# A change to a kernel

A Trainium2 kernel in Tile. Each change is traced through the code before it is run; then its result is given, and at the end why.

## The inputs

From the reference program:

~~~python
kernel_name = 'mk_vit_tower_d1_tok_img256_e98e00'
~~~

The reference program's inputs, by name, type and shape:

~~~text
x: float32 [4, 64, 512, 64]
L0_tok_W: float32 [256, 1152]
L0_attn_Wq: float32 [256, 256]
L0_attn_bq: float32 [256]
L0_attn_Wk: float32 [256, 256]
L0_attn_bk: float32 [256]
L0_attn_Wv: float32 [256, 256]
L0_attn_bv: float32 [256]
L0_attn_decay: float32 [256]
L0_attn_ln1_g: float32 [256]
L0_attn_ln1_b: float32 [256]
L0_attn_W1: float32 [1024, 256]
L0_attn_b1: float32 [1024]
L0_attn_W2: float32 [256, 1024]
L0_attn_b2: float32 [256]
L0_attn_ln2_g: float32 [256]
L0_attn_ln2_b: float32 [256]
L0_ffn_router_w: float32 [8, 256]
L0_ffn_w1: float32 [8, 256, 256]
L0_ffn_b1: float32 [8, 256]
L0_ffn_w2: float32 [8, 256, 256]
L0_ffn_b2: float32 [8, 256]
~~~

## The kernel

This version passes the check below.

~~~python
from contextlib import ExitStack
from itertools import zip_longest
import numpy as np
import concourse.bass as bass
import concourse.tile as tile
from concourse import mybir
from concourse.bass import ts
from concourse.masks import make_identity
from concourse._compat import with_exitstack
F32 = mybir.dt.float32
I32 = mybir.dt.int32
U16 = mybir.dt.uint16
AF = mybir.ActivationFunctionType
ALU = mybir.AluOpType
AX = mybir.AxisListType
P = 128
PATCH, STRIDE = 16, 8
NF = PATCH // 2 + 1
EPS = 1e-5
TERMS = list(range(NF)) + [NF + f for f in range(1, NF - 1)]
BQ, BK, BV, DEC, G1, B1, G2, B2, MB1, EB1 = 0, 2, 4, 6, 8, 10, 12, 14, 16, 24
@with_exitstack
def vit_tower_kernel(
    ctx: ExitStack,
    tc: tile.TileContext,
    x: bass.AP,
    coef: bass.AP,
    wtok: bass.AP,
    wqkv: bass.AP,
    vecs: bass.AP,
    w1: bass.AP,
    w2: bass.AP,
    mb2: bass.AP,
    rw: bass.AP,
    wex: bass.AP,
    route_c: bass.AP,
    out: bass.AP,
):
    nc = tc.nc
    B, NBLK, _, XW = x.shape
    D = wtok.shape[1]
    C = P // 2
    H = w1.shape[1]
    E = rw.shape[1]
    KD, KH = D // P, H // P
    J = STRIDE // 2
    TT = 4
    BLK = TT * P
    U = TT // 2
    NV = 8
    NQ = XW // (J * NV) // TT
    NT = len(TERMS)
    S = 2 * P
    NW = wex.shape[1]
    NB = B * NBLK
    NTOK = NB * BLK
    RW = D + 4
    FIRST, DIFF, SECOND, NUMBER = D, D + 1, D + 2, D + 3
    NS = NB - 1
    PERB = 2 * BLK // S
    FULL = [max(0, PERB * n - (E - 1)) for n in range(NS)]
    FULL.append(PERB * NS + E - 1)
    REG = NTOK + S
    SPARE = E - 1
    ROWS = E * REG + SPARE * S
    KMAX = FULL[NS] - FULL[NS - 1]
    const = ctx.enter_context(tc.tile_pool(name="const", bufs=1))
    early = ExitStack()
    emb = early.enter_context(tc.tile_pool(name="emb", bufs=1, side="right"))
    xpool = early.enter_context(tc.tile_pool(name="xp", bufs=1, side="right"))
    def load_x(i):
        xb = xpool.tile([P, XW], F32, name="xb")
        nc.sync.dma_start(out=xb, in_=x[i // NBLK, i % NBLK])
        return xb
    wu = emb.tile([P, 5, J, D], F32)
    with tc.tile_pool(name="prep", bufs=1) as prep:
        cf = prep.tile([P, 8, NT], F32)
        nc.sync.dma_start(out=cf, in_=coef)
        wf = prep.tile([P, NT, D], F32)
        wv = wtok.rearrange("(r c) d -> c r d", c=C)
        for h in range(2):
            rows = slice(h * C, (h + 1) * C)
            nc.sync.dma_start(out=wf[rows, 0:NF, :], in_=wv[:, 0:NF, :])
            nc.sync.dma_start(out=wf[rows, NF:NT, :], in_=wv[:, NF + 1 : 2 * NF - 1, :])
        xs = {0: load_x(0)}
        freq = list(range(NF)) + list(range(1, NF - 1))
        for odd in range(2):
            terms = [r for r in range(NT) if freq[r] % 2 == odd]
            for j in range(J):
                to = wu[:, 1 + odd, j, :]
                for r in terms:
                    if r == terms[0]:
                        nc.vector.tensor_scalar(to, wf[:, r, :], cf[:, j, r : r + 1], None, ALU.mult)
                    else:
                        nc.vector.scalar_tensor_tensor(to, wf[:, r, :], cf[:, j, r : r + 1], to, ALU.mult, ALU.add)
        nc.vector.scalar_tensor_tensor(wu[:, 3], wu[:, 1], 3.0, wu[:, 2], ALU.mult, ALU.subtract)
        nc.vector.tensor_tensor(wu[:, 0], wu[:, 1], wu[:, 2], ALU.add)
        nc.vector.tensor_tensor(wu[:, 4], wu[:, 1], wu[:, 2], ALU.subtract)
    vec = const.tile([P, vecs.shape[1]], F32)
    nc.sync.dma_start(out=vec, in_=vecs)
    wqkv_sb = const.tile([P, 3, KD, D], F32)
    nc.sync.dma_start(out=wqkv_sb, in_=wqkv.rearrange("w (k p) d -> p w k d", p=P))
    w1_sb = const.tile([P, KD, H], F32)
    nc.sync.dma_start(out=w1_sb, in_=w1.rearrange("(k p) h -> p k h", p=P))
    w2_sb = const.tile([P, KH, D], F32)
    nc.sync.dma_start(out=w2_sb, in_=w2.rearrange("(k p) d -> p k d", p=P))
    rw_sb = const.tile([P, KD, E], F32)
    nc.sync.dma_start(out=rw_sb, in_=rw.rearrange("(k p) e -> p k e", p=P))
    mb2_sb = const.tile([P, D], F32)
    nc.sync.dma_start(out=mb2_sb, in_=mb2.partition_broadcast(P))
    rc = const.tile([P, 2, P], F32)
    nc.sync.dma_start(out=rc, in_=route_c)
    ident = const.tile([P, P], F32)
    make_identity(nc, ident)
    mhalf = const.tile([P, 2, TT], F32)
    nc.gpsimd.memset(mhalf, -0.5)
    key0 = const.tile([P, TT, E], F32)
    for e in range(E):
        nc.gpsimd.memset(key0[:, :, e : e + 1], float(E - e))
    tile_f = const.tile([1, KMAX], F32)
    nc.gpsimd.iota(tile_f, pattern=[[1, KMAX]], base=0, channel_multiplier=0, allow_small_or_imprecise_dtypes=True)
    ones_e = const.tile([1, E], F32)
    nc.gpsimd.memset(ones_e, 1.0)
    euler = const.tile([P, TT], F32)
    nc.gpsimd.memset(euler, float(np.e))
    first = const.tile([P, E + 1], F32)
    for e in range(E + 1):
        nc.gpsimd.memset(first[:, e : e + 1], float(e * REG))
    cnt = const.tile([P, E], F32)
    nc.gpsimd.tensor_copy(cnt, first[:, :E])
    taken = const.tile([1, E], F32)
    nc.gpsimd.memset(taken, 0.0)
    none = const.tile([P, 2, RW], F32)
    nc.gpsimd.memset(none, 0.0)
    nc.gpsimd.iota(
        none[:, :, NUMBER : NUMBER + 1].bitcast(I32), pattern=[[1, 2]], base=NTOK, channel_multiplier=2
    )
    dram = ctx.enter_context(tc.tile_pool(name="dram", bufs=1, space=bass.MemoryType.DRAM))
    one = ctx.enter_context(tc.tile_pool(name="one", bufs=1))
    two = ctx.enter_context(tc.tile_pool(name="two", bufs=2))
    three = ctx.enter_context(tc.tile_pool(name="three", bufs=3))
    four = ctx.enter_context(tc.tile_pool(name="four", bufs=4))
    six = ctx.enter_context(tc.tile_pool(name="six", bufs=6))
    five = ctx.enter_context(tc.tile_pool(name="five", bufs=5))
    twelve = ctx.enter_context(tc.tile_pool(name="twelve", bufs=12))
    small = ctx.enter_context(tc.tile_pool(name="small", bufs=2))
    p_mm = ctx.enter_context(tc.tile_pool(name="p_mm", bufs=4, space=bass.MemoryType.PSUM))
    p_tm = ctx.enter_context(tc.tile_pool(name="p_tm", bufs=3, space=bass.MemoryType.PSUM))
    p_sm = ctx.enter_context(tc.tile_pool(name="p_sm", bufs=1, space=bass.MemoryType.PSUM))
    def fold(w, g, b, to):
        n, M = w.shape[1], w.shape[3] // P
        ps = p_sm.tile([P, n * M], F32, name="sm")
        for i in range(n):
            for m in range(M):
                for k in range(KD):
                    nc.tensor.matmul(
                        ps[:, i * M + m : i * M + m + 1],
                        lhsT=w[:, i, k, ts(m, P)],
                        rhs=vec[:, b + k : b + k + 1],
                        start=k == 0,
                        stop=k == KD - 1,
                    )
        nc.vector.tensor_tensor(vec[:, to : to + n * M], vec[:, to : to + n * M], ps, ALU.add)
        for k in range(KD):
            nc.scalar.mul(w[:, :, k, :], w[:, :, k, :], vec[:, g + k : g + k + 1])
    class Norm:
        def __init__(self):
            self.st = small.tile([P, TT, 6], F32, name="st")
            self.mv = small.tile([P, TT, 2], F32, name="mv")
        def stats(self, src, t):
            nc.vector.bn_stats(self.st[:, t, :], src[:, t, :])
            nc.vector.bn_aggr(self.mv[:, t, :], self.st[:, t, :])
        def factors_here(self):
            self.rstd = small.tile([P, 1, TT], F32, name="rstd1")
            y, var, t = self.rstd[:, 0, :], self.mv[:, :, 1], self.st[:, :, 0]
            bits = y.bitcast(I32)
            nc.vector.tensor_scalar(var, var, EPS, None, ALU.add)
            nc.vector.tensor_scalar(bits, var.bitcast(I32), 1, None, ALU.arith_shift_right)
            nc.vector.tensor_scalar(bits, bits, -1.0, float(0x5F375A00), ALU.mult, ALU.add)
            for _ in range(3):
                nc.vector.tensor_tensor(t, y, y, ALU.mult)
                nc.vector.scalar_tensor_tensor(t, t, -0.5, var, ALU.mult, ALU.mult)
                nc.vector.scalar_tensor_tensor(y, t, 1.5, y, ALU.add, ALU.mult)
        def factors(self, twice=False):
            n = 2 if twice else 1
            self.rstd = small.tile([P, n, TT], F32, name=f"rstd{n}")
            nc.gpsimd.tensor_scalar(self.rstd[:, 0, :], self.mv[:, :, 1], EPS, None, ALU.add)
            if twice:
                nc.gpsimd.tensor_scalar(
                    self.rstd[:, 1, :], self.mv[:, :, 1], 1.0 + EPS, EPS * EPS, ALU.mult, ALU.add
                )
            nc.gpsimd.tensor_tensor(self.rstd, self.rstd, mhalf[:, 0:n, :], ALU.pow)
        def apply(self, dst, src, i=0):
            for t in range(TT):
                nc.vector.tensor_scalar(
                    dst[:, t, :D],
                    src[:, t, :],
                    self.mv[:, t, 0:1],
                    self.rstd[:, i, t : t + 1],
                    ALU.subtract,
                    ALU.mult,
                )
    def to_features(dst, src):
        for k in range(KD):
            ps = p_mm.tile([P, BLK], F32, name="mm")
            for t in range(TT):
                nc.tensor.transpose(ps[:, ts(t, P)], src[:, t, ts(k, P)], ident)
            nc.scalar.copy(dst[:, k, :], ps)
    def halves(a):
        return [a.bitcast(U16)[:, :, i : 2 * D : 2] for i in (1, 0)]
    class Turn:
        def split(self, src):
            planes = one.tile([P, TT, 2 * D], U16, name="planes")
            for i, half in enumerate(halves(src)):
                nc.scalar.copy(planes[:, :, i * D : (i + 1) * D], half)
            self.start([planes.rearrange("p t d -> p (t d)")])
        def start(self, planes):
            self.turned = one.tile([P, TT, 2, KD, P], U16, name="turned")
            n = TT // len(planes)
            for j, plane in enumerate(planes):
                to = self.turned[:, j * n : (j + 1) * n]
                nc.sync.dma_start(out=to.rearrange("p t i k q -> p (t i k) q"), in_=plane, transpose=True)
        def join(self, dst, copy):
            for k in range(KD):
                to = dst[:, k, :].bitcast(U16).rearrange("p (t q i) -> p i t q", t=TT, i=2)
                for i in range(2):
                    copy(to[:, 1 - i], self.turned[:, :, i, k, :])
    def feature_mm(w, rhs, m):
        ps = p_mm.tile([P, BLK], F32, name="mm")
        for k in range(KD):
            nc.tensor.matmul(ps, lhsT=w[:, k, ts(m, P)], rhs=rhs[:, k, :], start=k == 0, stop=k == KD - 1)
        return ps
    def rows_of(i):
        return out[ts(i, BLK), :].rearrange("(q t) d -> q t d", q=P)
    carry = const.tile([P, KD], F32)
    class Block:
        def __init__(self, i):
            self.i = i
        def differences(self, xb):
            w = J * NV
            s0 = xb[:, : w * (NQ + 1)].rearrange("p (w n) -> p w n", n=NQ + 1)
            s1, s2, s3 = [
                xb[:, w * (NQ * r + 1) : w * (NQ * (r + 1) + 1)].rearrange("p (w n) -> p w n", n=NQ)
                for r in range(1, TT)
            ]
            self.xv = emb.tile([P, 5, w, NQ], F32, name="xv")
            v = [self.xv[:, i] for i in range(5)]
            def more(to, a, by, b):
                nc.vector.scalar_tensor_tensor(to, a, by, b, ALU.mult, ALU.add)
            def less(to, a, b):
                nc.vector.tensor_tensor(to, a, b, ALU.subtract)
            less(v[1], s3, s2)
            less(v[2], s2, s1)
            more(v[2], v[2], -2.0, v[1])
            more(v[1], s1, -2.0, v[1])
            less(v[3], s3, s1)
            less(v[0], s0[:, :, :NQ], s2)
            more(v[0], v[0], 2.0, v[3])
            less(v[4], s0[:, :, 1:], s2)
            more(v[4], v[3], -2.0, v[4])
        def embed(self):
            xv = self.xv.rearrange("p i (j w) n -> p i j (w n)", j=J)
            self.h = three.tile([P, TT, D], F32, name="h")
            h = [self.h[:, t, :] for t in range(TT)]
            def products(which):
                ps = p_tm.tile([P, 2, D], F32, name="tm")
                for n, i in enumerate(which):
                    for j in range(J):
                        nc.tensor.matmul(
                            ps[:, n, :], lhsT=xv[:, i, j, :], rhs=wu[:, i, j, :], start=j == 0, stop=j == J - 1
                        )
                return ps
            def scaled(to, a, by, b, op):
                nc.vector.scalar_tensor_tensor(to, a, by, b, ALU.mult, op)
            ab = emb.tile([P, 2, D], F32, name="ab")
            nc.scalar.copy(ab, products((1, 2)))
            a, b = ab[:, 0, :], ab[:, 1, :]
            p, q = h[0], h[3]
            scaled(p, b, 1.0 / 3, a, ALU.add)
            scaled(q, b, -1.0 / 3, a, ALU.add)
            yield
            ps = products((3, 0))
            c, m0 = ps[:, 0, :], ps[:, 1, :]
            norm = Norm()
            scaled(h[2], c, 2.0 / 3, p, ALU.subtract)
            scaled(h[1], c, 1.0 / 3, q, ALU.subtract)
            scaled(h[0], m0, 0.5, p, ALU.subtract)
            scaled(h[0], c, 1.0 / 6, h[0], ALU.add)
            scaled(h[3], c, 4.0 / 3, q, ALU.subtract)
            for t in range(TT - 1):
                norm.stats(self.h, t)
            yield
            nc.vector.tensor_tensor(h[3], products((4,))[:, 0, :], h[3], ALU.add)
            norm.stats(self.h, TT - 1)
            norm.factors(twice=True)
            yield
            self.z = one.tile([P, TT, D], F32, name="z")
            self.zz = one.tile([P, TT, D], F32, name="zz")
            norm.apply(self.zz, self.h, 1)
            norm.apply(self.z, self.h, 0)
        def split1(self):
            self.turn = Turn()
            self.turn.split(self.zz)
        def features1(self):
            self.hT = two.tile([P, KD, BLK], F32, name="hT")
            if self.i == 0:
                to_features(self.hT, self.zz)
                return
            self.turn.join(self.hT, nc.vector.tensor_copy)
        def retention(self, m):
            if m == 0:
                self.kv = one.tile([P, KD, BLK], F32, name="kv")
                self.ret = one.tile([P, KD, BLK], F32, name="ret")
            ks = two.tile([P, BLK], F32, name="ks")
            at = slice(m, m + 1)
            def tiles_order(a):
                return a.rearrange("p (r w) -> p w r", r=TT)
            def own_order(a):
                return a.rearrange("p (w r) -> p w r", r=TT)
            pk = feature_mm(wqkv_sb[:, 1], self.hT, m)
            nc.scalar.activation(own_order(ks), tiles_order(pk), AF.Identity, bias=vec[:, BK + m : BK + m + 1])
            pv = feature_mm(wqkv_sb[:, 2], self.hT, m)
            nc.vector.scalar_tensor_tensor(
                own_order(self.kv[:, m, :]),
                tiles_order(pv),
                vec[:, BV + m : BV + m + 1],
                own_order(ks),
                ALU.add,
                ALU.mult,
            )
            nc.vector.tensor_tensor_scan(
                ks,
                vec[:, DEC + m : DEC + m + 1].to_broadcast([P, BLK]),
                self.kv[:, m, :],
                0.0 if self.i % NBLK == 0 else carry[:, at],
                ALU.mult,
                ALU.add,
            )
            nc.vector.tensor_copy(carry[:, at], ks[:, BLK - 1 : BLK])
            pq = feature_mm(wqkv_sb[:, 0], self.hT, m)
            nc.vector.scalar_tensor_tensor(
                tiles_order(self.ret[:, m, :]),
                tiles_order(pq),
                vec[:, BQ + m : BQ + m + 1],
                own_order(ks),
                ALU.add,
                ALU.mult,
            )
        def residual(self):
            norm = Norm()
            for u in range(U):
                ps = p_tm.tile([P, 2, D], F32, name="tm")
                for i in range(2):
                    for k in range(KD):
                        nc.tensor.transpose(
                            ps[:, i, ts(k, P)], self.ret[:, k, ts(2 * u + i, P)], ident
                        )
                nc.vector.tensor_tensor(self.z[:, ts(u, 2), :], ps, self.z[:, ts(u, 2), :], ALU.add)
                for i in range(2):
                    norm.stats(self.z, 2 * u + i)
            norm.factors_here()
            self.zz = one.tile([P, TT, D], F32, name="zz")
            norm.apply(self.zz, self.z)
        def sum_up(self):
            nc.vector.tensor_tensor(self.h, self.h, self.z, ALU.add)
            nc.vector.tensor_tensor(self.h, self.h, mb2_sb.unsqueeze(1).to_broadcast([P, TT, D]), ALU.add)
        def split2(self):
            self.turn = Turn()
            self.turn.split(self.zz)
        def features2(self):
            self.hT = two.tile([P, KD, BLK], F32, name="hT")
            if self.i in (0, NS):
                to_features(self.hT, self.zz)
                return
            self.turn.join(self.hT, nc.scalar.copy)
        def mlp_in(self, m):
            if m == 0:
                self.aT = one.tile([P, KH, BLK], F32, name="aT")
            ps = feature_mm(w1_sb, self.hT, m)
            nc.scalar.activation(self.aT[:, m, :], ps, AF.Relu, bias=vec[:, MB1 + m : MB1 + m + 1])
        def mlp_out(self, u):
            if u == 0:
                self.norm = Norm()
            ps = p_tm.tile([P, 2, D], F32, name="tm")
            for i in range(2):
                for k in range(KH):
                    nc.tensor.matmul(
                        ps[:, i, :],
                        lhsT=self.aT[:, k, ts(u * 2 + i, P)],
                        rhs=w2_sb[:, k, :],
                        start=k == 0,
                        stop=k == KH - 1,
                    )
            nc.vector.tensor_tensor(self.h[:, ts(u, 2), :], ps, self.h[:, ts(u, 2), :], ALU.add)
            for i in range(2):
                self.norm.stats(self.h, u * 2 + i)
            if u == U - 1:
                self.norm.factors_here() if self.i >= NS - 1 else self.norm.factors()
                self.tok = one.tile([P, TT, D], F32, name="tok")
                self.norm.apply(self.tok, self.h)
                if self.i == NS:
                    nc.vector.tensor_tensor(self.h, self.h, self.tok, ALU.add)
                    return
                mean, rstd = self.norm.mv[:, :, 0], self.norm.rstd[:, 0, :]
                self.by = small.tile([P, 2, TT], F32, name="by")
                nc.vector.tensor_scalar(self.by[:, 0, :], rstd, 1.0, None, ALU.add)
                nc.vector.scalar_tensor_tensor(self.by[:, 1, :], mean, -1.0, rstd, ALU.mult, ALU.mult)
        def store(self):
            by = self.by
            for t in range(TT):
                nc.scalar.activation(
                    self.h[:, t, :],
                    self.h[:, t, :],
                    AF.Identity,
                    bias=by[:, 1, t : t + 1],
                    scale=by[:, 0, t : t + 1],
                )
            self.stored = nc.sync.dma_start(out=rows_of(self.i), in_=self.h)
            unordered("sums", self.stored, ())
        def rows(self):
            self.row = two.tile([P, TT, RW], I32, name="row")
            for i, half in enumerate(halves(self.tok)):
                nc.scalar.copy(self.row.bitcast(U16)[:, :, i * D : (i + 1) * D], half)
            nc.gpsimd.iota(
                self.row[:, :, NUMBER : NUMBER + 1],
                pattern=[[1, TT]],
                base=self.i * BLK,
                channel_multiplier=TT,
            )
        def turn3(self):
            self.turn = Turn()
            self.turn.start([self.row.bitcast(U16)[:, t, : 2 * D] for t in range(TT)])
        def join3(self):
            self.tokT = one.tile([P, KD, BLK], F32, name="tokT")
            self.turn.join(self.tokT, nc.vector.tensor_copy)
        def features3(self):
            self.tokT = one.tile([P, KD, BLK], F32, name="tokT")
            to_features(self.tokT, self.tok)
        def logits(self, t):
            if t == 0:
                self.lg = p_sm.tile([P, TT, E], F32, name="sm")
            for k in range(KD):
                nc.tensor.matmul(
                    self.lg[:, t, :],
                    lhsT=self.tokT[:, k, ts(t, P)],
                    rhs=rw_sb[:, k, :],
                    start=k == 0,
                    stop=k == KD - 1,
                )
        def choose(self):
            ps = self.lg
            shape = [P, TT, E]
            def wide(a):
                return a.unsqueeze(2).to_broadcast(shape)
            lg = small.tile(shape, F32, name="lg")
            top = small.tile([P, TT], F32, name="top")
            if self.i == NS:
                first_key = small.tile([P, TT], F32, name="first_key")
            else:
                first_key = self.row.bitcast(F32)[:, :, FIRST]
            nc.vector.tensor_copy(lg, ps)
            nc.vector.tensor_reduce(top, lg, AX.X, ALU.max)
            nc.vector.tensor_tensor(lg, lg, wide(top), ALU.subtract)
            key = small.tile(shape, F32, name="key")
            self.oh = oh = small.tile([P, 2, TT, E], F32, name="oh")
            nc.vector.scalar_tensor_tensor(key, lg, 0.0, key0, ALU.is_equal, ALU.mult)
            nc.vector.tensor_reduce(first_key, key, AX.X, ALU.max)
            nc.vector.tensor_tensor(oh[:, 0], key, wide(first_key), ALU.is_equal)
            nc.vector.scalar_tensor_tensor(lg, oh[:, 0], -3.0e38, lg, ALU.mult, ALU.add)
            second = small.tile([P, TT], F32, name="second")
            nc.vector.tensor_reduce(second, lg, AX.X, ALU.max)
            nc.vector.tensor_tensor(key, lg, wide(second), ALU.is_equal)
            nc.vector.tensor_tensor(key, key, key0, ALU.mult)
            nc.vector.tensor_reduce(top, key, AX.X, ALU.max)
            nc.vector.tensor_tensor(oh[:, 1], key, wide(top), ALU.is_equal)
            self.both = small.tile(shape, F32, name="both")
            nc.vector.tensor_tensor(self.both, oh[:, 0], oh[:, 1], ALU.add)
            self.ex = small.tile([P, TT], F32, name="ex")
            nc.gpsimd.tensor_tensor(self.ex, euler, second, ALU.pow)
        def weights(self, diff, second):
            share = small.tile([P, TT], F32, name="share")
            nc.vector.tensor_scalar(share, self.ex, 1.0, None, ALU.add)
            nc.vector.reciprocal(share, share)
            nc.vector.tensor_tensor(second, share, self.ex, ALU.mult)
            nc.vector.tensor_tensor(diff, share, second, ALU.subtract)
        def combine(self):
            diff = small.tile([P, TT], F32, name="diff")
            second = small.tile([P, TT], F32, name="second")
            self.weights(diff, second)
            shape = [P, TT, E]
            self.share = self.both
            nc.vector.tensor_tensor(self.share, self.both, second.unsqueeze(2).to_broadcast(shape), ALU.mult)
            first = self.oh[:, 0]
            nc.vector.tensor_tensor(first, first, diff.unsqueeze(2).to_broadcast(shape), ALU.mult)
            nc.vector.tensor_tensor(self.share, self.share, first, ALU.add)
        def place(self):
            oh = self.oh
            ps = p_sm.tile([P, 2, TT, E], F32, name="sm")
            for i in range(2):
                nc.tensor.matmul(ps[:, i], lhsT=rc[:, i, :], rhs=self.both, start=True, stop=True)
            before = small.tile([P, TT, E], F32, name="before")
            nc.vector.tensor_copy(before[:, 0, :], cnt)
            for t in range(TT):
                upto = cnt if t == TT - 1 else before[:, t + 1, :]
                nc.vector.tensor_tensor(upto, ps[:, 1, t, :], before[:, t, :], ALU.add)
            nc.vector.tensor_tensor(before, ps[:, 0], before, ALU.add)
            nc.vector.tensor_tensor(oh, oh, before.unsqueeze(1).to_broadcast([P, 2, TT, E]), ALU.mult)
            to = small.tile([P, 2, TT], I32, name="to")
            rowf = small.tile([P, 2, TT], F32, name="rowf")
            nc.vector.tensor_reduce(rowf, oh, AX.X, ALU.add)
            nc.vector.tensor_copy(to, rowf)
            self.weights(self.row.bitcast(F32)[:, :, DIFF], self.row.bitcast(F32)[:, :, SECOND])
            writes = []
            for t in range(TT):
                for c in range(2):
                    write = nc.gpsimd.indirect_dma_start(
                        out=xbuf,
                        out_offset=bass.IndirectOffsetOnAxis(ap=to[:, c, t : t + 1], axis=0),
                        in_=self.row[:, t, :],
                        in_offset=None,
                    )
                    unordered("rows", write, ())
                    writes.append(write)
            if self.i == 0:
                spare = xbuf[E * REG :, :].rearrange("(i p c) d -> p i (c d)", i=SPARE, p=P)
                zeros = none.rearrange("p c d -> p (c d)").unsqueeze(1).to_broadcast([P, SPARE, 2 * RW])
                write = nc.sync.dma_start(out=spare, in_=zeros.bitcast(I32))
                unordered("rows", write, ())
                writes.append(write)
                write = nc.sync.dma_start(
                    out=out[NTOK:, :].rearrange("(p c) d -> p c d", p=P), in_=none[:, :, :D]
                )
                unordered("sums", write, ())
            return writes
        def pads(self, writes):
            ends = small.tile([1, E], I32, name="ends")
            nc.vector.tensor_copy(ends, cnt[0:1, :])
            for e in range(E):
                end = nc.sync.value_load(ends[:, e : e + 1], min_val=e * REG, max_val=e * REG + NTOK)
                pad = xbuf[bass.ds(end, S), :].rearrange("(p c) d -> p c d", p=P)
                write = nc.sync.dma_start(out=pad, in_=none.bitcast(I32))
                unordered("rows", write, ())
                writes.append(write)
    def after(what, others):
        for other in others:
            tc.add_manual_dep(
                what.ins,
                other.ins.name,
                mybir.DependencyInfo(mybir.DependencyClass.Sync, mybir.DependencyReason.DATA),
                reason="rows",
            )
    def unordered(name, what, others):
        tc.declare_no_dep(what.ins, group=name, keep=[o.ins for o in others], reason="rows of their own")
        after(what, others)
        tc.add_to_no_dep_group(name, what.ins)
    xbuf = dram.tile([ROWS, RW], I32, name="xbuf")
    def take(n, block, writes):
        k = FULL[n] - FULL[n - 1]
        if not k:
            return
        full = small.tile([1, E], F32, name="full")
        nc.vector.tensor_tensor(full, cnt[0:1, :], first[0:1, :E], ALU.subtract)
        if n == NS:
            nc.vector.tensor_scalar(full, full, float(S - 1), None, ALU.add)
        whole = small.tile([1, E], I32, name="whole")
        nc.vector.tensor_copy(whole, full)
        nc.vector.tensor_scalar(whole, whole, S.bit_length() - 1, None, ALU.arith_shift_right)
        nc.vector.tensor_copy(full, whole)
        nc.vector.tensor_tensor(full, full, taken, ALU.subtract)
        upto = small.tile([1, E + 1], F32, name="upto")
        nc.vector.memset(upto[:, 0:1], 0.0)
        nc.vector.tensor_tensor_scan(upto[:, 1:], ones_e, full, 0.0, ALU.mult, ALU.add)
        base = small.tile([1, E + 1], F32, name="base")
        nc.vector.tensor_tensor(base[:, :E], taken, upto[:, :E], ALU.subtract)
        nc.vector.tensor_scalar(base[:, E:], upto[:, E:], -1.0, None, ALU.mult)
        nc.vector.scalar_tensor_tensor(base, base, float(S), first[0:1, :], ALU.mult, ALU.add)
        step = small.tile([1, E], F32, name="step")
        nc.vector.tensor_tensor(step, base[:, 1:], base[:, :E], ALU.subtract)
        shape = [1, k, E]
        past = small.tile([1, KMAX, E], F32, name="past")[:, :k, :]
        nc.vector.tensor_tensor(
            past,
            tile_f[:, :k].unsqueeze(2).to_broadcast(shape),
            upto[:, 1:].unsqueeze(1).to_broadcast(shape),
            ALU.is_ge,
        )
        table_f = small.tile([1, 2, KMAX], F32, name="table_f")[:, :, :k]
        nc.vector.tensor_reduce(table_f[:, 0, :], past, AX.X, ALU.add)
        nc.vector.tensor_tensor(past, past, step.unsqueeze(1).to_broadcast(shape), ALU.mult)
        nc.vector.tensor_reduce(table_f[:, 1, :], past, AX.X, ALU.add)
        nc.vector.scalar_tensor_tensor(
            table_f[:, 1, :], tile_f[:, :k], float(S), table_f[:, 1, :], ALU.mult, ALU.add
        )
        table = four.tile([1, 3, KMAX], I32, name="table")[:, :, :k]
        nc.vector.tensor_scalar(table[:, 0, :], table_f[:, 0, :], float(P), float((E - 1) * P), ALU.mult, ALU.min)
        nc.vector.tensor_scalar(table[:, 1, :], table_f[:, 1, :], base[:, 0:1], None, ALU.add)
        if block.i >= NS - 2:
            nc.vector.tensor_scalar(table[:, 2, :], table_f[:, 0, :], float(E - 1), None, ALU.min)
        if n < NS:
            nc.vector.tensor_scalar(upto, upto, float(k), None, ALU.min)
            nc.vector.tensor_tensor(taken, taken, upto[:, 1:], ALU.add)
            nc.vector.tensor_tensor(taken, taken, upto[:, :E], ALU.subtract)
        for t in range(k):
            tiles.append(Tile(table, t, block, writes if t == 0 else []))
    bank, loaded = [], []
    def load_bank():
        early.close()
        late = ctx.enter_context(tc.tile_pool(name="late", bufs=1, side="right"))
        bank.append(late.tile([P, E, NW], F32, name="bank"))
        for e in range(E):
            nc.scalar.dma_start(out=bank[0][:, e, :], in_=wex[ts(e, P), :])
            loaded.append(e)
            yield
    AHEAD = 4
    tiles = []
    added = []
    class Tile:
        def __init__(self, table, t, block, writes):
            self.table, self.t, self.block, self.writes = table, t, block, writes
        def load(self):
            t = self.t
            self.w = five.tile([P, NW], F32, name="w")
            if self.block.i < NS - 2:
                wrow = nc.sync.value_load(self.table[:, 0, t : t + 1], min_val=0, max_val=(E - 1) * P)
                nc.sync.dma_start(out=self.w, in_=wex[bass.ds(wrow, P), :])
            def rows():
                row = nc.sync.value_load(self.table[:, 1, t : t + 1], min_val=0, max_val=ROWS - S)
                return xbuf[bass.ds(row, S), :]
            self.xh = six.tile([P, 2 * KD, S], U16, name="xh")
            read = nc.sync.dma_start(out=self.xh, in_=rows().bitcast(U16)[:, : 2 * D], transpose=True)
            unordered("rows", read, self.writes)
            self.xg = twelve.tile([P, 2, RW - D], I32, name="xg")
            read = nc.sync.dma_start(out=self.xg, in_=rows()[:, D:].rearrange("(c p) d -> p c d", p=P))
            unordered("rows", read, self.writes)
        def fetch(self):
            if self.block.i >= NS - 2:
                assert len(loaded) == E
                t = self.t
                e = nc.vector.value_load(self.table[:, 2, t : t + 1], min_val=0, max_val=E - 1)
                nc.vector.tensor_copy(self.w.unsqueeze(1), bank[0][:, bass.ds(e, 1), :])
        def turn(self):
            self.xT = two.tile([P, KD, S], F32, name="xT")
            halves = self.xT.rearrange("p k s -> p (k s)").bitcast(U16).rearrange("p (k s i) -> p k s i", k=KD, i=2)
            for i in range(2):
                nc.scalar.copy(halves[:, :, :, 1 - i], self.xh[:, i * KD : (i + 1) * KD, :])
        def enter(self):
            self.ge = two.tile([P, KD, S], F32, name="ge")
            ps = p_mm.tile([P, KD, S], F32, name="mm")
            for m in range(KD):
                for k in range(KD):
                    nc.tensor.matmul(
                        ps[:, m, :],
                        lhsT=self.w[:, k * D + m * P : k * D + (m + 1) * P],
                        rhs=self.xT[:, k, :],
                        start=k == 0,
                        stop=k == KD - 1,
                    )
            for m in range(KD):
                nc.scalar.activation(
                    self.ge[:, m, :], ps[:, m, :], AF.Gelu, bias=self.w[:, 5 * D + m : 5 * D + m + 1]
                )
        def leave(self):
            w = self.w
            ps = p_tm.tile([P, 2, D], F32, name="tm")
            for c in range(2):
                for k in range(KD):
                    nc.tensor.matmul(
                        ps[:, c, :],
                        lhsT=self.ge[:, k, ts(c, P)],
                        rhs=w[:, (2 + k) * D : (3 + k) * D],
                        start=k == 0,
                        stop=k == KD - 1,
                    )
            share = small.tile([P, 2], F32, name="tile_share")
            tag = w[:, 5 * D + KD : 5 * D + KD + 1]
            nc.vector.scalar_tensor_tensor(
                share, self.xg.bitcast(F32)[:, :, FIRST - D], tag, self.xg.bitcast(F32)[:, :, DIFF - D], ALU.is_equal, ALU.mult
            )
            nc.vector.tensor_tensor(share, share, self.xg.bitcast(F32)[:, :, SECOND - D], ALU.add)
            y = four.tile([P, 2, D], F32, name="y")
            nc.vector.tensor_tensor(y, ps, w[:, 4 * D : 5 * D].unsqueeze(1).to_broadcast([P, 2, D]), ALU.add)
            for c in range(2):
                nc.vector.tensor_scalar(y[:, c, :], y[:, c, :], share[:, c : c + 1], None, ALU.mult)
            before = added[-2:] + [self.block.stored]
            for c in range(2):
                add = nc.gpsimd.indirect_dma_start(
                    out=out,
                    out_offset=bass.IndirectOffsetOnAxis(
                        ap=self.xg[:, c, NUMBER - D : NUMBER - D + 1], axis=0
                    ),
                    in_=y[:, c, :],
                    in_offset=None,
                    compute_op=ALU.add,
                )
                unordered("sums", add, before)
                added.append(add)
    class Expert:
        def __init__(self, e, block):
            self.e, self.block = e, block
        def load(self):
            self.w = bank[0][:, self.e, :]
        def fetch(self):
            pass
        def turn(self):
            pass
        def enter(self):
            self.ge = one.tile([P, KD, BLK], F32, name=("kv", "ret")[self.e % 2])
            for m in range(KD):
                ps = p_mm.tile([P, BLK], F32, name="mm")
                for k in range(KD):
                    nc.tensor.matmul(
                        ps,
                        lhsT=self.w[:, k * D + m * P : k * D + (m + 1) * P],
                        rhs=self.block.tokT[:, k, :],
                        start=k == 0,
                        stop=k == KD - 1,
                    )
                nc.scalar.activation(
                    self.ge[:, m, :], ps, AF.Gelu, bias=self.w[:, 5 * D + m : 5 * D + m + 1]
                )
        def leave(self):
            w, h = self.w, self.block.h
            for u in range(U):
                ps = p_tm.tile([P, 2, D], F32, name="tm")
                for i in range(2):
                    for k in range(KD):
                        nc.tensor.matmul(
                            ps[:, i, :],
                            lhsT=self.ge[:, k, ts(2 * u + i, P)],
                            rhs=w[:, (2 + k) * D : (3 + k) * D],
                            start=k == 0,
                            stop=k == KD - 1,
                        )
                y = one.tile([P, U, D], F32, name="zz")
                nc.vector.tensor_tensor(
                    y, ps, w[:, 4 * D : 5 * D].unsqueeze(1).to_broadcast([P, 2, D]), ALU.add
                )
                for i in range(2):
                    t = 2 * u + i
                    share = self.block.share[:, t, self.e : self.e + 1]
                    nc.vector.scalar_tensor_tensor(h[:, t, :], y[:, i, :], share, h[:, t, :], ALU.mult, ALU.add)
                if self.e == E - 1:
                    queue = nc.sync if u else nc.scalar
                    store = queue.dma_start(
                        out=rows_of(self.block.i)[:, ts(u, 2), :], in_=h[:, ts(u, 2), :]
                    )
                    unordered("sums", store, ())
    at = dict(load=0, fetch=0, turn=0, enter=0, leave=0)
    def advance(what, upto):
        while at[what] < min(upto, len(tiles)):
            getattr(tiles[at[what]], what)()
            at[what] += 1
    def expert_step(fetch=True):
        n = at["enter"]
        advance("load", n + AHEAD)
        advance("turn", n + 2)
        if fetch:
            advance("fetch", n + AHEAD)
        advance("enter", n + 1)
        advance("leave", n)
    blocks = [Block(i) for i in range(NB)]
    LEFT = 3
    def slot(known):
        if len(tiles) - at["enter"] > LEFT and at["enter"] + 2 <= known:
            expert_step()
    MANUAL = {
        mybir.EngineType.SP,
        mybir.EngineType.PE,
        mybir.EngineType.DVE,
        mybir.EngineType.Activation,
    }
    with tc.manual_schedule(engines=MANUAL):
        blocks[0].differences(xs.pop(0))
        xs[1] = load_x(1)
        for i in range(NS):
            new = blocks[i]
            known = len(tiles)
            mid = blocks[i - 1] if i >= 1 else None
            old = blocks[i - 2] if i >= 2 else None
            embed = new.embed()
            next(embed)
            if at["enter"] == 0:
                advance("turn", 2)
            if mid:
                mid.features2()
            if old:
                old.rows()
                old.turn3()
                old.store()
            next(embed)
            next(embed)
            if mid:
                mid.sum_up()
            next(embed, None)
            slot(known)
            if old:
                old.join3()
            if i == 0:
                fold(wqkv_sb, G1, B1, BQ)
            for m in range(KH):
                if mid:
                    mid.mlp_in(m)
                if m == 1 and i:
                    new.split1()
                if m == TT - 1:
                    slot(known)
                if m == KH - 3:
                    blocks[i + 1].differences(xs.pop(i + 1))
                    new.features1()
            if old:
                for t in range(TT):
                    old.logits(t)
            for m in range(KD):
                new.retention(m)
                if old and m == 0:
                    old.choose()
            if old:
                take(old.i + 1, old, old.place())
            if i + 2 < NB:
                xs[i + 2] = load_x(i + 2)
            slot(known)
            if mid:
                mid.mlp_out(0)
            new.residual()
            slot(known)
            if at["enter"] == 0:
                advance("load", 2)
            if i == 0:
                fold(w1_sb.unsqueeze(1), G2, B2, MB1)
            else:
                new.split2()
            if mid:
                mid.mlp_out(1)
        last, mid, old = blocks[NS], blocks[NS - 1], blocks[NS - 2]
        embed = last.embed()
        next(embed)
        mid.features2()
        old.rows()
        old.turn3()
        old.store()
        next(embed)
        next(embed)
        mid.sum_up()
        next(embed, None)
        expert_step()
        weights = load_bank()
        old.join3()
        for m in range(KH):
            mid.mlp_in(m)
            if m in (1, 2, 4, 5, 7):
                next(weights)
            if m == 1:
                last.split1()
            if m == TT - 1:
                expert_step()
            if m == KH - 3:
                last.features1()
        for t in range(TT):
            old.logits(t)
        next(weights)
        old.choose()
        expert_step()
        next(weights)
        mid.mlp_out(0)
        next(weights)
        take(NS - 1, old, old.place())
        expert_step(fetch=False)
        mid.mlp_out(1)
        last.retention(0)
        mid.features3()
        mid.rows()
        mid.store()
        last.retention(1)
        for t in range(TT):
            mid.logits(t)
        mid.choose()
        expert_step()
        writes = mid.place()
        last.residual()
        expert_step()
        expert_step()
        expert_step()
        mid.pads(writes)
        take(NS, mid, writes)
        last.features2()
        last.sum_up()
        for m in range(KH):
            last.mlp_in(m)
        expert_step()
        last.mlp_out(0)
        expert_step()
        last.mlp_out(1)
        rest = tiles[at["load"] :]
        del tiles[at["load"] :]
        for e in range(E):
            tiles.extend(rest[len(rest) * e // (E - 1) : len(rest) * (e + 1) // (E - 1)])
            tiles.append(Expert(e, last))
        expert_step()
        expert_step()
        last.features3()
        for t in range(TT):
            last.logits(t)
        last.choose()
        last.combine()
        while at["leave"] < len(tiles):
            expert_step()
def _dft():
    t = np.arange(PATCH)[:, None]
    f = np.arange(NF)[None, :]
    a = 2 * np.pi * ((t * f) % PATCH) / PATCH
    full = np.concatenate([np.cos(a), -np.sin(a)], axis=1) / np.sqrt(PATCH)
    full = full[:, TERMS].reshape(2, 2, 4, len(TERMS)).transpose(1, 0, 2, 3).reshape(2, 8, len(TERMS))
    return np.ascontiguousarray(np.repeat(full, 64, axis=0).astype(np.float32))
def _experts(w1, w2, b1, b2):
    E, D, _ = w1.shape
    parts = [w.reshape(E, -1, P, D).transpose(0, 2, 1, 3).reshape(E, P, -1) for w in (w1, w2)]
    tag = np.repeat(np.arange(E, 0, -1, dtype=np.float32)[:, None, None], P, axis=1)
    parts += [np.repeat(b2[:, None, :], P, axis=1), b1.reshape(E, -1, P).transpose(0, 2, 1), tag]
    return np.concatenate(parts, axis=2).reshape(E * P, -1)
def _segments(x):
    B, C, T, V = x.shape
    x = np.concatenate([x, np.repeat(x[:, :, -1:], STRIDE, axis=2)], axis=2)
    x = x.reshape(B, C, T // STRIDE + 1, 2, STRIDE // 2, V // 8, 8).transpose(0, 5, 3, 1, 4, 6, 2)
    parts = [x[..., r::4] for r in range(4)]
    parts = [p.reshape(B, V // 8, 2 * C, -1) for p in parts]
    return np.concatenate(parts, axis=3)
def kernel(**inputs):
    import concourse.bacc as bacc
    from concourse.bass_utils import run_bass_kernel_spmd
    a = {k.removeprefix("L0_"): np.asarray(v) for k, v in inputs.items()}
    def columns(v):
        return v.reshape(-1, P).T
    vecs = [
        columns(a[n])
        for n in (
            "attn_bq",
            "attn_bk",
            "attn_bv",
            "attn_decay",
            "attn_ln1_g",
            "attn_ln1_b",
            "attn_ln2_g",
            "attn_ln2_b",
            "attn_b1",
            "ffn_b1",
        )
    ]
    given = {
        "x": _segments(a["x"]),
        "coef": _dft(),
        "wtok": a["tok_W"].T,
        "wqkv": np.stack([a["attn_Wq"].T, a["attn_Wk"].T, a["attn_Wv"].T]),
        "vecs": np.concatenate(vecs, axis=1),
        "w1": a["attn_W1"].T,
        "w2": a["attn_W2"].T,
        "mb2": a["attn_b2"],
        "rw": a["ffn_router_w"].T,
        "wex": _experts(a["ffn_w1"], a["ffn_w2"], a["ffn_b1"], a["ffn_b2"]),
        "route_c": np.stack([np.triu(np.ones((P, P)), 1), np.ones((P, P))], axis=1).astype(np.float32),
    }
    B, C, T, V = a["x"].shape
    nc = bacc.Bacc("TRN2", target_bir_lowering=False, num_devices=1)
    arrays, args = {}, []
    for name, v in given.items():
        arrays[f"in_{name}"] = np.ascontiguousarray(v)
        args.append(nc.dram_tensor(f"in_{name}", v.shape, F32, kind="ExternalInput").ap())
    n, D = B * V * (T // STRIDE), a["tok_W"].shape[0]
    shape = (n + 256, D)
    args.append(nc.dram_tensor("out_0", shape, F32, kind="ExternalOutput").ap())
    with tile.TileContext(nc) as tc:
        vit_tower_kernel(tc, *args)
    r = run_bass_kernel_spmd(nc, [arrays], core_ids=[0])
    return np.asarray(r.results[0]["out_0"])[:n].reshape(B, -1, D)
~~~

## The check

Each version is built for the chip and then run in the instruction-level simulator with its race detector on. The run must end, and the outputs must be finite and agree with the reference within bounds. A version can fail by a data race, a semaphore race, a deadlock, NaN or inf, wrong values, a read of memory that it has not written, or a refusal by the build. The simulator fills memory that was never written with NaN and refuses most reads of bytes that still belong to an earlier tile. Tile gives a tile its slot at its first write; tiles of one tag take their slots in the order in which the code first writes them, while other ready work may be reordered; a deadlock over slots is found when the kernel is built. The race detector takes semaphore waits and drains, with what follows from them, as order. Queue order serves between TensorE's matmuls and transposes, except in the row-tile case below; on another engine it does not order a compute instruction's write after an earlier compute instruction's read, whatever the distance. It also counts as data races, when nothing orders them, two engines on one PSUM bank and 32-partition quadrant, reads included; two matmuls from different row tiles of one tiling mode into one bank and quadrant; and two Pool instructions in which different Q7 cores both read or both write the same 16 partitions, the cores being counted from each operand's start partition. A wait on an engine's compute instruction covers its earlier compute instructions. Most reads of SBUF or PSUM bytes last written under another tensor's name are refused, padding included.

## Change 1, to the kernel above

~~~diff
--- before.py
+++ after.py
@@ -303,7 +303,7 @@
             self.turn.split(self.zz)
         def features1(self):
             self.hT = two.tile([P, KD, BLK], F32, name="hT")
-            if self.i == 0:
+            if self.i in (0, NS):
                 to_features(self.hT, self.zz)
                 return
             self.turn.join(self.hT, nc.vector.tensor_copy)
@@ -378,11 +378,13 @@
                 self.aT = one.tile([P, KH, BLK], F32, name="aT")
             ps = feature_mm(w1_sb, self.hT, m)
             nc.scalar.activation(self.aT[:, m, :], ps, AF.Relu, bias=vec[:, MB1 + m : MB1 + m + 1])
-        def mlp_out(self, u):
+        def mlp_out(self, u, between=None):
             if u == 0:
                 self.norm = Norm()
             ps = p_tm.tile([P, 2, D], F32, name="tm")
             for i in range(2):
+                if i and between:
+                    between()
                 for k in range(KH):
                     nc.tensor.matmul(
                         ps[:, i, :],
@@ -636,8 +638,9 @@
             if self.block.i >= NS - 2:
                 assert len(loaded) == E
                 t = self.t
-                e = nc.vector.value_load(self.table[:, 2, t : t + 1], min_val=0, max_val=E - 1)
-                nc.vector.tensor_copy(self.w.unsqueeze(1), bank[0][:, bass.ds(e, 1), :])
+                engine, copy = ((nc.vector, nc.vector.tensor_copy), (nc.scalar, nc.scalar.copy))[t % 2]
+                e = engine.value_load(self.table[:, 2, t : t + 1], min_val=0, max_val=E - 1)
+                copy(self.w.unsqueeze(1), bank[0][:, bass.ds(e, 1), :])
         def turn(self):
             self.xT = two.tile([P, KD, S], F32, name="xT")
             halves = self.xT.rearrange("p k s -> p (k s)").bitcast(U16).rearrange("p (k s i) -> p k s i", k=KD, i=2)
@@ -661,7 +664,7 @@
                 )
         def leave(self):
             w = self.w
-            ps = p_tm.tile([P, 2, D], F32, name="tm")
+            self.ps = ps = p_tm.tile([P, 2, D], F32, name="tm")
             for c in range(2):
                 for k in range(KD):
                     nc.tensor.matmul(
@@ -671,6 +674,8 @@
                         start=k == 0,
                         stop=k == KD - 1,
                     )
+        def sums(self):
+            w, ps = self.w, self.ps
             share = small.tile([P, 2], F32, name="tile_share")
             tag = w[:, 5 * D + KD : 5 * D + KD + 1]
             nc.vector.scalar_tensor_tensor(
@@ -745,12 +750,14 @@
                         out=rows_of(self.block.i)[:, ts(u, 2), :], in_=h[:, ts(u, 2), :]
                     )
                     unordered("sums", store, ())
-    at = dict(load=0, fetch=0, turn=0, enter=0, leave=0)
+        def sums(self):
+            pass
+    at = dict(load=0, fetch=0, turn=0, enter=0, leave=0, sums=0)
     def advance(what, upto):
         while at[what] < min(upto, len(tiles)):
             getattr(tiles[at[what]], what)()
             at[what] += 1
-    def expert_step(fetch=True):
+    def expert_step(fetch=True, sums=True):
         n = at["enter"]
         advance("load", n + AHEAD)
         advance("turn", n + 2)
@@ -758,6 +765,8 @@
             advance("fetch", n + AHEAD)
         advance("enter", n + 1)
         advance("leave", n)
+        if sums:
+            advance("sums", n)
     blocks = [Block(i) for i in range(NB)]
     LEFT = 3
     def slot(known):
@@ -807,6 +816,8 @@
                 if m == KH - 3:
                     blocks[i + 1].differences(xs.pop(i + 1))
                     new.features1()
+            if i == NS - 1:
+                slot(known)
             if old:
                 for t in range(TT):
                     old.logits(t)
@@ -849,8 +860,6 @@
             mid.mlp_in(m)
             if m in (1, 2, 4, 5, 7):
                 next(weights)
-            if m == 1:
-                last.split1()
             if m == TT - 1:
                 expert_step()
             if m == KH - 3:
@@ -861,35 +870,39 @@
         old.choose()
         expert_step()
         next(weights)
+        last.retention(0)
+        writes = old.place()
         mid.mlp_out(0)
         next(weights)
-        take(NS - 1, old, old.place())
+        take(NS - 1, old, writes)
         expert_step(fetch=False)
         mid.mlp_out(1)
-        last.retention(0)
+        last.retention(1)
         mid.features3()
         mid.rows()
-        mid.store()
-        last.retention(1)
+        expert_step()
         for t in range(TT):
             mid.logits(t)
         mid.choose()
-        expert_step()
+        expert_step(sums=False)
         writes = mid.place()
+        advance("sums", at["leave"])
+        mid.pads(writes)
         last.residual()
+        mid.store()
+        take(NS, mid, writes)
         expert_step()
         expert_step()
-        expert_step()
-        mid.pads(writes)
-        take(NS, mid, writes)
         last.features2()
         last.sum_up()
         for m in range(KH):
             last.mlp_in(m)
+            if m == TT - 1:
+                expert_step()
         expert_step()
-        last.mlp_out(0)
+        last.mlp_out(0, expert_step)
         expert_step()
-        last.mlp_out(1)
+        last.mlp_out(1, expert_step)
         rest = tiles[at["load"] :]
         del tiles[at["load"] :]
         for e in range(E):
@@ -902,7 +915,7 @@
             last.logits(t)
         last.choose()
         last.combine()
-        while at["leave"] < len(tiles):
+        while at["sums"] < len(tiles):
             expert_step()
 def _dft():
     t = np.arange(PATCH)[:, None]
~~~

### Trace

1. Hunks in order.
 - `features1`: block NS goes through `to_features` (PE, tag mm) instead of `turn.join`.
 - `mlp_out`: optional `between` call between the two column groups of one p_tm tile.
 - `fetch`: odd `t` uses nc.scalar for the register load and bank copy into `w`.
 - `leave` is split: matmuls stay, and `sums` takes the share, y and the accumulating DMAs.
 - `at`, `expert_step` and `Expert.sums` gain a sums stage.
 - An extra `slot(known)` in trip NS-1.
 - Tail: `last.split1` goes; `last.retention(0)` and `old.place()` move up; `mid.store()` moves down; `mid.pads` and `take(NS...)` move up; expert steps are respread.
 - Final loop runs until sums is complete.

2. `features1`. Does anything still need `last.turn`? `features2` for i in (0, NS) returns after `to_features`, and `join3` is only called on old blocks. Block NS has no reader of `turned`. `zz` is written by `norm.apply(self.zz, self.h, 1)` at the last `next(embed, None)`, before `features1` at m = KH-3. `hT` has two slots: mid's hT from `features2` is still read by mlp_in while last's takes the other. The older one was last used by mid's retention, in trip NS-1. Closed.

3. `mlp_out` with `between`. Does the second group's `start` clear has_written for an unfinished first group? The i=0 group runs k=0..KH-1 with stop before `between()` is called, so its sum is complete; the Trainium skill's PSUM page says a first matmul clears bits, not data. p_tm has 3 slots. During `between` the open tiles are mlp_out's ps and one `leave` ps, freed in the same step's `sums`: two live. Nothing inside allocates Norm, so `self.norm` keeps its st and mv slots. `between()` takes no argument and matches `expert_step`'s defaults.

4. `fetch` on ScalarE. The operands are `self.w.unsqueeze(1)` [P,1,NW] and `bank[0][:, bass.ds(e, 1), :]`, both SBUF F32, a plain copy ScalarE can do. The register is loaded on the same engine that uses it. `table[:, 2]` is written under `block.i >= NS - 2`, the same condition as in fetch. The assert: E must be 8, since the tail calls `next(weights)` 5 + 3 times. The first tiles of block NS-2 come from `take(NS - 1, old, writes)`, after the eighth next. Closed by that order.

5. Counts of tiles, for the `fetch=False` step: can a tile be entered before its `w` is fetched? FULL[n] = max(0, 4n-7): 0, 0, 1, 5, 9. Trip 3's take adds 1, trip 4's adds 4, total 5. Trip 5: known 5, slots 1 and 2 bring enter to 2 (3 remain); take gives 9; slots 3 and 4 pass with enter+2 = 4 and 5 <= 5, enter 4, remain 5. Trip 6: 5 to 3, take, 7 to 5. So each later trip ends with 5 remaining. The new slot in trip NS-1 sees 3 > 3, false, and does nothing there. In the tail three steps leave 2, take adds 4 to make 6, then the `fetch=False` step enters one of the two older tiles, loaded by sync DMA in `load` (block NS-3). The next step is the new `expert_step()` after `mid.rows()`: it fetches up to n+4 before it enters. Closed by `advance("fetch", n + AHEAD)` preceding `advance("enter", n + 1)`.

6. `w` slots: five. `sums` now reads w later than leave. At step n, load reaches index n+3; unfinished are n-1, n, n+1, n+2, n+3: five. For `expert_step(sums=False)` index n-1 keeps its w past the step; would the next load make six live? `advance("sums", at["leave"])` stands after `mid.place()` and before any next step. So slot reuse depends only on instructions earlier in program order, which matters because SP, PE, DVE and Activation are manually ordered. First writes remain in index order although two engines make them.

7. p_tm with the deferred sums: one `leave` ps stays open across `mid.place()`, whose PSUM is p_sm. It is freed before `last.residual()`. p_sm has one slot: old.logits, old.choose (last reader of lg), old.place, then mid.logits, mid.choose, mid.place. No overlap.

8. `last.retention(0)` earlier: carry was finished by mid's retention in trip NS-1; the kv and ret slots were released after mid.residual in that trip. hT of last exists from m = KH-3. Expert's use of tags kv and ret is after last.residual. Closed.

9. `old.place()` before `mid.mlp_out(0)`: cnt is updated in place and read by take, with no other cnt writer between. `writes` is passed on unchanged. `old.row` has FIRST from choose and NUMBER from rows. The small-pool oh, both and ex of old are consumed before mid.choose.

10. `mid.store()` later: is `block.stored` set before its use? Only tiles of `take(NS, mid, writes)` have block mid, and take follows store. Block old's store is before the tail's sum_up. Tiles summed before `mid.store` hold rows of blocks up to NS-3, so their accumulates do not touch mid's out rows. For mid's tiles `before = added[-2:] + [self.block.stored]` gives a completion wait. mid.h has its own slot of three, and `by` is not reallocated since block NS returns early in mlp_out.

11. `mid.pads(writes)` earlier: pad rows are [end, end+S) by cnt after mid.place; full-tile reads in flight end at or below the old counts, and scattered rows lie under end. No shared bytes. The first of take(NS)'s tiles receives `writes` with the pads appended, and later reads sit behind its wait on SP. All transposing DMAs are on SP, so there is one transpose stream.

12. Order of accumulations: sums go in index order and each waits on the previous tile's two adds. Duplicates inside one DMA do not arise, as a token occurs once per expert and pad numbers are `NTOK + 2p + c`. The final loop: once enter = len, n = len and leave and sums both reach the end; Expert has `sums`. After take(NS) adds 18, there are 21 remaining; seven steps leave 14, of which 11 are unloaded, and these form `rest`. xg (twelve) and xh (six) cover their lifetimes: xh is freed by turn, and xg lags load by about five plus adds in flight that precede it.

13. Weighing: the riskiest access is the later read of `w` and ps in `sums`, closed by `advance("sums", at["leave"])` before the next load, and next the late `mid.store`, closed by `before` containing `self.block.stored`. No fault was found; the forecast is that the version passes.

Verdict before the run: it passes the check (chance of passing: 85 in 100).

### Result

The version passed the check.

## Why change 1 passed

A near version deadlocked:

~~~text
DeadlockException: Deadlock detected!
Tile w_19061 (needed by I-19096, InstTensorCopy from kernel.py::643) is waiting for a slot of tag 'w' (without tag= or offset=, a tile's tag is its name) of pool 'five' (bufs=5); all of that tag's slots are held by w_18280, w_18551, w_18574, w_18701, w_18813.
Tile xh_19528 (needed by I-19538, InstDmaTransposeAnt from kernel.py::632) is waiting for a slot of tag 'xh' (without tag= or offset=, a tile's tag is its name) of pool 'six' (bufs=6); all of that tag's slots are held by xh_19062, xh_19137, xh_19231, xh_19309, xh_19382, xh_19457.
If the tiles on a line above must be live at the same time, raise bufs= for their tag or give some of them another tag.
[cut]
~~~

From that version to this one:

~~~diff
--- before.py
+++ after.py
@@ -887,4 +887,5 @@
         expert_step(sums=False)
         writes = mid.place()
+        advance("sums", at["leave"])
         mid.pads(writes)
         last.residual()
~~~

The easiest place to break was tag `w`, whose pool has `bufs=5`. Before step n, tile n-1 has not left. `advance("fetch", n + AHEAD)` reaches index n+3, so n-1 to n+3 fill all five slots. `sums` still reads `w` (the tag and bias columns), so `expert_step(sums=False)` leaves tile n-1 unfinished. `advance("sums", at["leave"])` finishes it before any later step writes a new `w`.

Without that line, the first step after `take(NS, mid, writes)` reaches a sixth `w`, the first tile of that take: t = 0, so `nc.vector.tensor_copy`. That fits the message: w_19061 needed by an InstTensorCopy, five others holding the tag. The oldest holder (likely w_18280) is freed only by DVE work of the late `sums`, which stands after this copy in the same step. DVE is in `MANUAL`, so the copy cannot be passed: a cycle. The waiting `xh_19528` is likely a consequence, with Activation's `turn` work stuck behind it.

The rule, that a slot comes at first write, comes from the stated Tile behaviour; the message shows its effect. The near version was refused while building, so nothing of it reaches a chip. The simulator pass does not settle the chip.

The trace in hindsight. Step 6 decided it: five slots, five unfinished tiles, and the deferred sums drained before the next step. One phrase is false there: "would the next load make six live". For this tile `block.i` is NS-1, so `load` only names `w`; its first write, and so its slot, comes in `fetch`, as the InstTensorCopy shows. The closing line covers both.

Recounted and right: FULL 0, 0, 1, 5, 9; 6 tiles after `take(NS - 1, old, writes)`; 18 added by `take(NS, mid, writes)`, giving 21; 14 after seven steps, 11 of them unloaded.

The result settles the doubt on p_tm slots at the build, and in the simulator the doubts on the earlier `mid.pads(writes)` and the later `mid.store()`. No step rested on unseen lines.

To carry over. When a stage that still reads a pooled tile is deferred past its step, count the live tiles at the next first write of that tag, and check that the deferred reads precede that write on the manually ordered engine.
